# A change to a kernel

A Trainium2 kernel in raw Bass. Each change is traced through the code before it is run; then its result is given, and at the end why.

## The inputs

From the reference program:

~~~python
kernel_name = 'mk_conv_attn_hybrid_d4_conv_nchw128_r4_25f6aa'
~~~

The reference program's inputs, by name, type and shape:

~~~text
x: float32 [16, 32, 16, 16]
L0_conv_w_theta: float32 [4, 32]
L0_conv_w_phi: float32 [4, 32]
L0_conv_w_g: float32 [16, 32]
L0_conv_w_o: float32 [32, 16]
L0_conv_gamma: float32 [1]
L1_conv_gamma: float32 [32]
L1_conv_beta: float32 [32]
L1_conv_W_in: float32 [128, 32]
L1_conv_conv_w: float32 [64, 1, 4]
L1_conv_conv_b: float32 [64]
L1_conv_W_x: float32 [34, 64]
L1_conv_W_dt: float32 [64, 2]
L1_conv_b_dt: float32 [64]
L1_conv_A_log: float32 [64, 16]
L1_conv_D_skip: float32 [64]
L1_conv_W_out: float32 [32, 64]
L1_conv_W_p: float32 [32, 32]
L1_conv_b_p: float32 [32]
L1_conv_s1: float32 [1]
L1_conv_s2: float32 [1]
L2_attn_Wq: float32 [256, 32]
L2_attn_Wk: float32 [256, 32]
L2_attn_Wv: float32 [256, 32]
L2_attn_Wu: float32 [32, 256]
L2_attn_bu: float32 [32]
L2_ffn_router_w: float32 [32, 8]
L2_ffn_router_b: float32 [8]
L2_ffn_expert_w: float32 [8, 32, 32]
L2_ffn_expert_b: float32 [8, 32]
L3_attn_edge_index: int32 [2, 1048576]
L3_attn_edge_values: float32 [1048576]
L3_attn_positions: float32 [65536, 3]
L3_attn_qkv_w: float32 [32, 96]
L3_attn_qkv_b: float32 [96]
L3_attn_proj_w: float32 [32, 32]
L3_attn_proj_b: float32 [32]
L3_attn_gate_w: float32 [4, 1]
L3_attn_gate_b: float32 [4]
L3_ffn_ffn_w1: float32 [33, 19, 32, 128]
L3_ffn_ffn_b1: float32 [33, 19, 128]
L3_ffn_ffn_w2: float32 [33, 19, 128, 32]
L3_ffn_ffn_b2: float32 [33, 19, 32]
L3_ffn_wq: float32 [33, 19, 32, 32]
L3_ffn_wk: float32 [33, 19, 32, 32]
L3_ffn_wv: float32 [33, 19, 32, 32]
L3_ffn_wo: float32 [33, 19, 32, 32]
L3_ffn_attn_mask: bool [33, 19]
L3_ffn_ffn_mask: bool [33, 19]
~~~

## The kernel

This version passes the check below. Parts that the changes do not touch are left out, as marked.

~~~python
from contextlib import ExitStack
import concourse.bass as bass
from concourse import mybir
ALU = mybir.AluOpType
ACT = mybir.ActivationFunctionType
F32 = mybir.dt.float32
BF16 = mybir.dt.bfloat16
I32 = mybir.dt.int32
U32 = mybir.dt.uint32
U8 = mybir.dt.uint8
AX_X = mybir.AxisListType.X
P = 128
C = 32
G = P // C
J = 4
N = 256
NT = J * N
HALF = 512
B = G * J
def broadcast_rows(ap, rows):
    return bass.AP(ap.tensor, ap.offset, [[0, rows]] + [list(x) for x in ap.ap])
def hybrid_kernel(nc, a, out):
    with ExitStack() as ctx:
        def sb(name, shape, dt=F32):
            return ctx.enter_context(nc.sbuf_tensor(name, shape, dt))
        def sem(name):
            return ctx.enter_context(nc.semaphore(name))
        ps = ctx.enter_context(nc.psum_tensor("ps", [P, 8, HALF], F32))
        def bank(k, n=1):
            return ps[:, k:k + n, :].rearrange("p a b -> p (a b)")
# ... lines 31 to 38 left out
        X = sb("X", [P, NT])
# ... lines 40 to 64 left out
        S = 16
# ... lines 66 to 72 left out
        late = sb("late", [P, 32 * P])
# ... lines 74 to 76 left out
        work = sb("work", [P, 23 * NT])
        def area(at, n):
            return work[:, at * NT:(at + n) * NT]
# ... lines 80 to 121 left out
        older, upto, after = band[:, 0, :], band[:, 1, :], band[:, 2, :]
# ... lines 123 to 156 left out
        CHUNK = 16
        GW = CHUNK
        SYMBOL = 6
        SPACE = SYMBOL + 1
# ... lines 161 to 206 left out
        KN = C + 1
# ... lines 208 to 219 left out
        wgt = late[:, 0:BL * KN].rearrange("p (b k) -> p b k", k=KN)
        msk = late[:, 3 * P:3 * P + BL * KN].rearrange("p (b k) -> p b k", k=KN)
        gate3 = late[:, 6 * P:8 * P].rearrange("p (b k) -> p b k", k=C)
# ... lines 223 to 234 left out
        sm3 = sb("sm3", [P, 2, 32])
        NB, NOPS = a["L3_ffn_attn_mask"].shape
        STEPS = NB * NOPS
# ... lines 238 to 244 stand in the diff
        k4 = area(6, 1)
        v4 = area(7, 1)
        p4 = area(8, 1)[:, 0:HALF]
        pt4 = area(9, 1)[:, 0:HALF]
        y4 = area(10, 1)
        w4 = area(11, 1)[:, 0:4 * C].rearrange("p (k c) -> p k c", c=C)
        w1_4 = area(11, 1)[:, HALF:HALF + F]
        w2_4 = area(11, 1)[:, HALF + F:HALF + F + C]
        b1_4 = area(11, 1)[:, HALF + F + C:HALF + F + C + 1]
        b2_4 = area(11, 1)[:, HALF + F + C + 8:HALF + F + C + 9]
        h_t = area(12, 1)[0:C, 0:C]
# ... lines 256 to 279 stand in the diff
        step_chain = sem("step_chain")
        attn_chain = sem("attn_chain")
        ffn_pe = sem("ffn_pe")
        ffn_act = sem("ffn_act")
# ... lines 284 to 383 left out
        normed = sem("normed")
# ... lines 385 to 417 left out
        x_new = sem("x_new")
        stored = sem("stored")
# ... lines 420 to 451 left out
        def load_w2():
# ... lines 453 to 456 left out
            for g in range(G):
# ... lines 458 to 460 left out
                yield rb_row[0:1, g, :], a["L2_ffn_router_b"].rearrange("(o e) -> o e", o=1)
        def load_experts():
            for g in range(G):
                yield e_bd[C * g:C * g + C, g, :].rearrange("p (e c) -> p e c", e=E2), \
                    a["L2_ffn_expert_w"].rearrange("e d c -> d e c")
                yield eb_bd[E2 * g:E2 * g + E2, C * g:C * g + C], a["L2_ffn_expert_b"]
        n_ex = 16 * len(list(load_experts()))
        def load_w3():
# ... lines 469 to 471 left out
            for g in range(G):
                r = slice(C * g, C * g + C)
                yield w_q3[r, r], qkv[:, 0:C]
                yield w_k3[r, r], qkv[:, C:2 * C]
                yield w_p3[r, r], a["L3_attn_proj_w"]
                yield b_q3[r, :], col(qkv_b)[0:C, :]
                yield b_k3[r, :], col(qkv_b)[C:2 * C, :]
                yield b_p3[r, :], col(a["L3_attn_proj_b"])
                for h in range(H3):
                    c = slice(2 * C + hd * h, 2 * C + hd * h + hd)
                    yield w_v3[r, h, hd * h:hd * h + hd], qkv[:, c]
                h, c = g, slice(2 * C + hd * g, 2 * C + hd * g + hd)
                yield b_v3[C * h + hd * h:C * h + hd * h + hd, :], col(qkv_b)[c, :]
                yield gate_w3[r, :], broadcast_rows(a["L3_attn_gate_w"][h, :], C)
                yield gate_b3[r, :], broadcast_rows(a["L3_attn_gate_b"][h:h + 1], C)
        n_w3 = 16 * len(list(load_w3()))
        n_w2 = 16 * len(list(load_w2()))
# ... lines 489 to 512 stand in the diff
        def chained(eng, chain):
            count = [0]
            def link(ins):
                count[0] += 1
                ins.then_inc(chain, 1)
                eng.wait_ge(chain, count[0])
            return link
        def weigh_planes(eng, k, q):
            r = slice(CHUNK * q, CHUNK * (q + 1))
            return eng.tensor_tensor(plane_hot[k],
                                     col_hot[:, r, :].unsqueeze(2).to_broadcast([P, CHUNK, PLANES, C]),
                                     weighed[:, r, :].unsqueeze(3).to_broadcast([P, CHUNK, PLANES, C]),
# ... lines 525 to 531 left out
        def _(sp):
            sp.dma_start(X[:, :].rearrange("p (j n) -> p j n", j=J),
# ... lines 534 to 563 left out
            for i in range(J * S):
# ... lines 565 to 567 left out
                for v in range(2):
                    sp.dma_start(b_buf[i % 4][64 * v:64 * v + 64, :],
                                 broadcast_rows(b_dram[j, S * v + n, :], 64)).then_inc(b_in[i % 4], 16)
# ... lines 571 to 573 left out
            for k, name in enumerate(("attn_mask", "ffn_mask")):
                sp.dma_start(steps_u8[:, k * STEPS:(k + 1) * STEPS],
                             a["L3_ffn_" + name].rearrange("(o b) n -> o (b n)", o=1)).then_inc(dma_m, 16)
            active = sp.alloc_register("sp_active")
            hold(sp, ctrl_ready, 1)
            sp.reg_load(active, ctrl[0:1, 0:1])
            with sp.Fori(0, ROUNDS) as outer:
                with sp.If_ne(active, 0):
# ... lines 582 to 590 stand in the diff
                                        sp.dma_start(dst, src).then_inc(dma_fa, 16)
# ... lines 592 to 606 stand in the diff
            link = chained(pool, pool_chain)
            nc.gpsimd.memset(nat0[:, :, :], 0.0).then_inc(filled, 1)
            nc.gpsimd.memset(wo_nat[:, :], 0.0).then_inc(filled, 1)
            nc.gpsimd.iota(seg_place[:, :], pattern=[[8192, SEG]], base=1, channel_multiplier=0,
                           allow_small_or_imprecise_dtypes=True).then_inc(place_sb, 1)
            link(nc.gpsimd.memset(ident[:, :], 0.0))
            link(nc.gpsimd.affine_select(out=ident[:, :], in_=ident[:, :], compare_op=ALU.not_equal,
                                         fill=1.0, base=0, pattern=[[-1, P]], channel_multiplier=1))
            link(nc.gpsimd.memset(averager[:, :], 0.0))
# ... lines 616 to 626 stand in the diff
                                allow_small_or_imprecise_dtypes=True))
            ones = sum(1 << SYMBOL * k for k in range(PLANES - 1))
            for k, width in ((0, EF), (1, GW)):
                for g in range(G):
                    nc.gpsimd.memset(g_base[:, k, g:g + 1], float(C * width * g + 1 - ones))
            for g in range(G):
                r = slice(C * g, C * g + C)
                link(nc.gpsimd.iota(weight[r, :], pattern=[[0, 1]], base=127 + 2 - 16 * SPACE,
                                    channel_multiplier=SPACE))
                for k, width in ((0, EF), (1, GW)):
                    link(nc.gpsimd.iota(p_base[r, k:k + 1], pattern=[[0, 1]], base=0,
                                        channel_multiplier=width))
# ... lines 639 to 650 left out
            for h in range(G):
                r = slice(C * h, C * h + C)
                link(nc.gpsimd.affine_select(out=diag[r, :], in_=diag[r, :], compare_op=ALU.not_equal,
                                             fill=1.0, base=0, pattern=[[-1, C]], channel_multiplier=1))
# ... lines 655 to 670 left out
            nc.gpsimd.tensor_copy(pick_state[:, :, :, :],
                                  diag[0:BC, :].rearrange("p (v n) -> p n v", v=2).unsqueeze(3)
                                  .to_broadcast([BC, S, 2, 64])).then_inc(w_rows_sb, 1)
# ... lines 674 to 689 left out
            for g in range(G):
                r = slice(C * g, C * g + C)
                link(nc.gpsimd.affine_select(out=head_scale[r, :], in_=head_scale[r, :],
                                             compare_op=ALU.is_ge, fill=0.0, base=0,
                                             pattern=[[-8, H3]], channel_multiplier=1))
                link(nc.gpsimd.affine_select(out=head_scale[r, :], in_=head_scale[r, :],
                                             compare_op=ALU.is_ge, fill=0.0, base=7,
                                             pattern=[[8, H3]], channel_multiplier=-1))
# ... lines 698 to 700 left out
            nc.gpsimd.iota(rank[:, :], pattern=[[-1, E2]], base=E2, channel_multiplier=0,
                           allow_small_or_imprecise_dtypes=True).then_inc(filled, 1)
# ... lines 703 to 707 left out
            def gather(i, done=gathered):
                nc.gpsimd.indirect_dma_start(
                    out=hit[:, i // C, 0, i % C:i % C + 1], out_offset=None,
                    in_=a["L3_attn_edge_values"].rearrange("(e o) -> e o", o=1),
                    in_offset=bass.IndirectOffsetOnAxis(ap=tab_i[:, i:i + 1], axis=0)).then_inc(done, 16)
# ... lines 713 to 727 left out
            pool.wait_ge(x_new, 2 * 2)
# ... lines 729 to 733 left out
            with pool.If(more > 0):
                pool.wait_ge(gathered, 16 * 2 * C)
                with pool.Fori(0, EDGES // (P * GW)) as t:
# ... lines 737 to 741 left out
                    pool.sem_inc(loop_passed, 1)
# ... lines 743 to 752 left out
            def window_bands(u):
# ... lines 754 to 758 left out
                nc.gpsimd.tensor_tensor(dst[:, :, :, 0, :], src,
                                        upto.unsqueeze(1).unsqueeze(1).to_broadcast([P, 2, WT, C]), ALU.mult)
                nc.gpsimd.tensor_tensor(dst[:, :, 0:WT - 1, 1, :], src[:, :, 1:, :],
                                        after.unsqueeze(1).unsqueeze(1).to_broadcast([P, 2, WT - 1, C]),
# ... lines 763 to 776 left out
            for h in range(H3):
                for k, dst in ((0, wgt), (1, msk)):
                    nc.gpsimd.dma_start(dst[C * h:C * h + C, :, 0:C],
# ... lines 780 to 785 stand in the diff
            act.wait_ge(proj0, 1)
            nc.scalar.activation(theta, bank(0, 2), ACT.Copy).then_inc(theta_sb, 1)
            act.wait_ge(vb_ps, 1)
# ... lines 789 to 794 left out
            def link(ins):
                n_act[0] += 1
                ins.then_inc(act_chain, 1)
                act.wait_ge(act_chain, n_act[0])
            def inverse_root(dst, src, eps):
                link(nc.scalar.activation(dst, src, ACT.Ln, bias=eps[:, :]))
# ... lines 801 to 838 left out
            for j in range(J):
# ... lines 840 to 843 left out
                nc.scalar.activation(dtu[:, r], pre, ACT.Relu, bias=b_dt[:, :]).then_inc(dt_parts, 1)
            act.wait_ge(dt_parts, J)
            link(nc.scalar.activation(dt_act, dt_act, ACT.Exp, scale=-1.0))
            for j in range(J):
                r = slice(j * NT, (j + 1) * NT)
                nc.scalar.activation(dt_act[:, r], dt_act[:, r], ACT.Ln, bias=1.0).then_inc(dt_log, 1)
# ... lines 850 to 906 left out
            for h in range(H3):
                last = nc.scalar.activation(q3[:, :, h, :], bank(4, 2).rearrange("p (s q) -> p s q", q=C),
                                            ACT.Identity, bias=b_qh[:, h:h + 1],
                                            scale=head_scale[:, h:h + 1])
            last.then_inc(q3_sb, 1)
            for jp in range(2):
                act.wait_ge(v3_ps, jp + 1)
                nc.scalar.activation(v3[jp].rearrange("p (g n) -> p g n", g=G),
                                     bank(4 * jp, 4).rearrange("p (g n) -> p g n", g=G),
                                     ACT.Identity, bias=b_v3[:, :]).then_inc(v3_sb, 1)
            for jp in range(2):
                for j in (2 * jp, 2 * jp + 1):
                    act.wait_ge(s3_shift, j + 1)
                    nc.scalar.activation(s3[j % 2], s3[j % 2], ACT.Exp).then_inc(s3_exp, 1)
                for j in (2 * jp, 2 * jp + 1):
                    act.wait_ge(o3_ps, j + 1)
                    nc.scalar.activation(o3[:, j * N:(j + 1) * N], bank(4 * (j % 2))[:, 0:N],
                                         ACT.Copy).then_inc(o3_sb, 1)
            norm_steps(6, eps5)
            active = act.alloc_register("act_active")
            hold(act, ctrl_ready, 1)
            act.reg_load(active, ctrl[0:1, 0:1])
            with act.Fori(0, ROUNDS) as outer:
                with act.If_ne(active, 0):
# ... lines 931 to 938 stand in the diff
                                hold(act, attn_pe, ATTN_PE * i + 2)
                                nc.scalar.activation(v4.rearrange("p (g t) -> p g t", g=G), ps[:, 4:8, 0:N],
                                                     ACT.Copy).then_inc(attn_act, 1)
                                for b in range(B):
                                    hold(act, attn_dve, ATTN_DVE * i + 2 + 3 * b)
                                    for h in range(2):
                                        last = nc.scalar.activation(p4[:, h * N:(h + 1) * N],
                                                                    bank(0)[:, h * N:(h + 1) * N], ACT.Exp,
                                                                    bias=nm4[:, h:h + 1], scale=float(C) ** -0.5,
                                                                    accum_out=sm4[:, h:h + 1])
                                    last.then_inc(attn_act, 1)
                                hold(act, attn_pe, ATTN_PE * i + 2 + 3 * B)
                                nc.scalar.activation(y4, bank(2, 2), ACT.Copy).then_inc(attn_act, 1)
# ... lines 952 to 964 stand in the diff
        def _(dve):
            link = chained(dve, dve_chain)
            V = nc.vector
            EH = HALF
            def edges(first, end):
                for piece in range(first, end):
# ... lines 971 to 973 left out
                    at = slice(part * EH, (part + 1) * EH)
                    r_, c_ = e_row[:, c % 2, at], e_col[:, c % 2, at]
                    x_, u_, key = e_x[:, at], e_u[:, at], e_key[:, at]
                    link(V.tensor_tensor(x_, r_, c_, ALU.bitwise_xor))
                    V.scalar_tensor_tensor(u_, x_, 8.0, r_, ALU.mult, ALU.max)
                    V.scalar_tensor_tensor(key, r_, float(C), x_, ALU.mult, ALU.add).then_inc(e_used, 1)
# ... lines 980 to 983 left out
                    link(V.tensor_tensor(per(key), per(key),
                                         seg_place[:, :].unsqueeze(1).to_broadcast([P, EH // SEG, SEG]), ALU.add))
                    link(V.scalar_tensor_tensor(key, u_, float(N), key, ALU.is_lt, ALU.mult))
# ... lines 987 to 1023 left out
            for h in range(2):
                V.scalar_tensor_tensor(X[:, half(h)], bank(4 + h), gamma0[:, :], X[:, half(h)], ALU.mult,
                                       ALU.add).then_inc(x_new, 1)
            dve.wait_ge(x_new, 2)
# ... lines 1028 to 1039 left out
            def norm_half(k, h, dst):
                dve.wait_ge(rstd_sb, 2 * k - 1 + h)
                return V.tensor_tensor(dst[:, half(h)], bank(h), rstd[:, half(h)], ALU.mult)
# ... lines 1043 to 1051 left out
            for h in range(2):
                norm_half(1, h, xn).then_inc(x1_sb, 1)
# ... lines 1054 to 1094 left out
            def hot_rows(k, q):
                for s_ in range(CHUNK):
                    at = CHUNK * q + s_
# ... lines 1098 to 1201 left out
            for h in range(2):
                link(norm_half(2, h, xn))
                V.tensor_scalar(xn[:, half(h)], xn[:, half(h)], ln_g[:, :], ln_b[:, :], ALU.mult,
                                ALU.add).then_inc(normed, 1)
            for h in range(2):
                dve.wait_ge(wp_ps, h + 1)
                V.scalar_tensor_tensor(X[:, half(h)], bank(4 + h), b_p[:, :], X[:, half(h)], ALU.add,
                                       ALU.add).then_inc(x_new, 1)
            more = dve.value_load(over_i[0:1, 0:1], min_val=0, max_val=P)
            with dve.If(more > 0):
# ... lines 1212 to 1215 left out
                with dve.Fori(0, EDGES // (P * GW)) as t:
                    inside = [0]
                    def glink(ins):
# ... lines 1219 to 1221 left out
                        dve.sem_inc(loop_passed, 1)
# ... lines 1223 to 1243 left out
                    dve.sem_inc(gen_done, 1)
                    assert inside[0] == GEN, inside[0]
                table_indices(flink).then_inc(tab_dve, 1)
            def norm(k):
                for h in range(2):
                    norm_half(k, h, xn).then_inc(normed, 1)
            dve.wait_ge(filled, FILLED["alone"])
            for h in range(2):
                dve.wait_ge(rstd_sb, 2 * 3 - 1 + h)
                V.tensor_tensor(xpad[:, 2 * h:2 * h + 2, C:], bank(h).rearrange("p (j t) -> p j t", t=N),
                                rstd[:, half(h)].rearrange("p (j t) -> p j t", t=N), ALU.mult).then_inc(normed, 1)
# ... lines 1255 to 1292 left out
            for h in range(2):
                V.scalar_tensor_tensor(X[:, half(h)], bank(6 + h), b_u[:, :], X[:, half(h)], ALU.add,
                                       ALU.add).then_inc(x_new, 1)
# ... lines 1296 to 1339 left out
            for t in range(TT):
# ... lines 1341 to 1346 left out
                V.tensor_tensor(mix[t % 2].rearrange("p (e g c) -> p g e c", e=E2, g=G),
                                bank(4 + 2 * (t % 2), 2).rearrange("p (g e c) -> p g e c", g=G, c=C),
                                w.to_broadcast([P, G, E2, C]), ALU.mult).then_inc(ex_sb, 1)
            dve.wait_ge(y2_part, TT)
            for h in range(2):
                V.tensor_tensor(X[:, half(h)], X[:, half(h)], bank(2 + h), ALU.add).then_inc(x_new, 1)
# ... lines 1353 to 1366 left out
            def block_scores(j):
# ... lines 1368 to 1374 left out
                link(V.tensor_reduce(mx3[:, k, :], keys, AX_X, ALU.max))
                V.tensor_tensor(keys, keys, mx3[:, k, :].unsqueeze(2).to_broadcast([P, G * BL, KN]),
                                ALU.subtract).then_inc(s3_shift, 1)
            def block_probs(j):
# ... lines 1379 to 1382 left out
                link(V.tensor_reduce(sm3[:, k, :], keys, AX_X, ALU.add))
# ... lines 1384 to 1386 left out
                link(V.tensor_tensor(a_, keys[:, :, 0:C], mx3[:, k, :].unsqueeze(2)
                                     .to_broadcast([P, G * BL, C]), ALU.add))
                link(V.tensor_tensor(a_, a_, sm3[:, k, :].unsqueeze(2).to_broadcast([P, G * BL, C]), ALU.mult))
                four = a3[k].rearrange("p (b g k) -> p b g k", g=G, k=C)
                link(V.tensor_tensor(four, four, gate3[:, :, :].unsqueeze(2).to_broadcast([P, BL, G, C]),
# ... lines 1392 to 1398 left out
                for j in (2 * jp, 2 * jp + 1):
                    block_probs(j)
            dve.wait_ge(p3_ps, 1)
# ... lines 1402 to 1438 stand in the diff
                    ins.then_inc(chain, 1)
                    hold(dve, chain, base + done[0])
                return link_
            active = dve.alloc_register("dve_active")
            hold(dve, ctrl_ready, 1)
            dve.reg_load(active, ctrl[0:1, 0:1])
            with dve.Fori(0, ROUNDS) as outer:
                with dve.If_ne(active, 0):
# ... lines 1447 to 1454 stand in the diff
                                alink = counted(attn_chain, ATTN_LINKS * i, done)
                                hold(dve, attn_pe, ATTN_PE * i + 1)
                                V.tensor_copy(k4, bank(2, 2)).then_inc(attn_dve, 1)
                                for b in range(B):
                                    hold(dve, attn_pe, ATTN_PE * i + 3 + 3 * b)
                                    alink(V.tensor_reduce(mx4, bank(0).rearrange("p (h k) -> p h k", h=2), AX_X,
                                                          ALU.max))
                                    V.tensor_scalar(nm4, mx4, -float(C) ** -0.5, None, ALU.mult).then_inc(attn_dve, 1)
                                    hold(dve, attn_act, ATTN_ACT * i + 3 + b)
                                    alink(V.reciprocal(mx4, sm4))
                                    V.tensor_tensor(p4.rearrange("p (h k) -> p h k", h=2),
                                                    p4.rearrange("p (h k) -> p h k", h=2),
                                                    mx4.unsqueeze(2).to_broadcast([P, 2, N]),
                                                    ALU.mult).then_inc(attn_dve, 1)
                                    hold(dve, attn_pe, ATTN_PE * i + 4 + 3 * b)
                                    alink(V.tensor_copy(pt4, bank(1)))
                                    dve.sem_inc(attn_dve, 1)
                                hold(dve, attn_pe, ATTN_PE * i + 3 + 3 * B)
                                V.tensor_copy(h4, bank(0, 2)).then_inc(attn_dve, 1)
                                hold(dve, attn_dve, ATTN_DVE * i + 2 + 3 * B)
                                V.tensor_copy(mx4, nm4).then_inc(attn_chain, 1)
                                assert done[0] + 1 == ATTN_LINKS
# ... lines 1477 to 1496 stand in the diff
            def keep_warm(count, k):
                for _ in range(count):
                    T.matmul(bank(k), zero_bf[:, :], idle_bf[:, :], start=True, stop=True, skip_group_check=True)
# ... lines 1500 to 1506 left out
            for k in range(3):
                both_halves(2 * k, bd0[:, k, :], X).then_inc(proj0, 1)
# ... lines 1509 to 1527 left out
            for j in range(J):
                for h in range(2):
                    for q in range(2):
                        at = (2 * j + h) * N + q * P
# ... lines 1532 to 1697 left out
            for h in range(2):
                pe.wait_ge(normed, h + 1)
                one_half(4, bd0[:, 3, :], xn, h).then_inc(wp_ps, 1)
            def stream_norm(k, news, free):
                for h in range(2):
                    pe.wait_ge(x_new, 2 * news - 1 + h)
                    one_half(0, centerer[:, :], X, h).then_inc(centred, 1)
# ... lines 1705 to 1711 left out
            with pe.If(more > 0):
                pe.wait_ge(w2_sb, 1)
                with pe.Fori(0, EDGES // (P * GW)) as t:
                    pe.wait_ge(gen_slots, t + 1)
                    pe.sem_inc(loop_passed, 1)
# ... lines 1717 to 1723 left out
            pe.wait_ge(normed, 2 * 2)
# ... lines 1725 to 1797 left out
            pe.wait_ge(normed, 2 * 3)
# ... lines 1799 to 1836 left out
            pe.wait_ge(normed, 2 * 4)
# ... lines 1838 to 1848 left out
            def block_scores(j):
                k = j % 2
                for b in range(BL):
                    at = b % 2 * G * KN
# ... lines 1853 to 1883 left out
            def per_batch(k, weight, src):
                for g in range(G):
                    r = slice(C * g, C * g + C)
                    for h in range(2):
# ... lines 1888 to 1893 stand in the diff
            with pe.Fori(0, ROUNDS) as outer:
                with pe.If_ne(active, 0):
# ... lines 1896 to 1903 stand in the diff
                                per_batch(2, w4[:, 1, :], h4).then_inc(attn_pe, 1)
                                for g in range(G):
                                    r = slice(C * g, C * g + C)
                                    for t in range(TT):
                                        last = T.matmul(bank(4 + g)[:, t * C:(t + 1) * C], h4[r, t * P:(t + 1) * P],
                                                        w4[r, 2, :], start=True, stop=True)
                                last.then_inc(attn_pe, 1)
                                hold(pe, attn_act, ATTN_ACT * i + 2)
                                hold(pe, attn_dve, ATTN_DVE * i + 1)
                                for b in range(B):
# ... lines 1914 to 1920 left out
                                    hold(pe, attn_dve, ATTN_DVE * i + 3 + 3 * b)
# ... lines 1922 to 1927 left out
                                    hold(pe, attn_dve, ATTN_DVE * i + 4 + 3 * b)
# ... lines 1929 to 1933 left out
                                    last.then_inc(attn_pe, 1)
                                hold(pe, attn_act, ATTN_ACT * i + 3 + B)
                                per_batch(0, w4[:, 3, :], y4).then_inc(attn_pe, 1)
# ... lines 1937 to 1958 stand in the diff
                            pe.reg_load(active, ctrl[0:1, 0:1])
_INS = [
    'x', 'L0_conv_w_theta', 'L0_conv_w_phi', 'L0_conv_w_g',
# ... lines 1962 to 1973 left out
def kernel(**inputs):
# ... lines 1975 to 1980 left out
    for name in _INS:
        a = _np.ascontiguousarray(inputs[name])
        arrays[f"in_{name}"] = a
        aps[name] = nc.dram_tensor(f"in_{name}", a.shape, _mybir.dt.from_np(a.dtype), kind="ExternalInput").ap()
# ... lines 1985 to 1988 left out
~~~

## The check

Each version is built for the chip and then run in the instruction-level simulator with its race detector on. The run must end, and the outputs must be finite and agree with the reference within bounds. A version can fail by a data race, a semaphore race, a deadlock, NaN or inf, wrong values, a read of memory that it has not written, or a refusal by the build. The simulator fills memory that was never written with NaN and refuses most reads of bytes that still belong to an earlier tile.

## Change 1, to the kernel above

~~~diff
--- before.py
+++ after.py
@@ -238,7 +238,6 @@
         F = a["L3_ffn_ffn_w1"].shape[-1]
         ROUNDS = 6
         assert ROUNDS * ROUNDS >= NB
-        NONE = 64
         h4 = area(0, 1)
         hid = area(1, 4)
         q4 = area(5, 1)
@@ -256,24 +255,28 @@
         mx4 = area(12, 1)[:, 64:66]
         nm4 = area(12, 1)[:, 72:74]
         sm4 = area(12, 1)[:, 80:82]
+        x_out = area(13, 1)
+        h_col = area(12, 1)[0:C, 128:128 + C]
+        per_op = lambda t: t.rearrange("p (b o) -> p b o", o=NOPS)
         steps_u8 = late[0:1, 1024:1024 + 320].bitcast(U8)[:, 0:2 * STEPS]
-        steps_f = late[0:1, 1408:1408 + 2 * STEPS].rearrange("p (t o) -> p t o", o=NOPS)
-        picked = late[0:1, 2688:2688 + 2 * STEPS].rearrange("p (t o) -> p t o", o=NOPS)
-        ops_at = sb("ops_at", [1, NB])
-        ops_back = sb("ops_back", [1, NB])
+        steps_f = late[0:1, 1408:1408 + 2 * STEPS]
+        picked = per_op(steps_f[:, 0:STEPS])
+        codes = per_op(late[0:1, 2688:2688 + STEPS])
+        codes_left = per_op(late[0:1, 3328:3328 + STEPS])
+        ops_at = sb("ops_at", [1, NOPS], U32)
+        code_base = per_op(area(12, 1)[0:1, 256:256 + STEPS])
+        code_top = sb("code_top", [1, NB])
         best8 = sb("best8", [1, 8])
         best8_i = sb("best8_i", [1, 8], U32)
-        op_f = sb("op_f", [1, 1])
-        one_hot = sb("one_hot", [1, NB])
-        flags = sb("flags", [1, 2, NB])
-        open_ = sb("open_", [1, NB])
-        from_block = sb("from_block", [1, 1])
-        found = sb("found", [1, 1])
-        next_block = sb("next_block", [1, 1])
-        ctrl_f = sb("ctrl_f", [1, 4])
-        ctrl = sb("ctrl", [1, 4], I32)
+        code8 = sb("code8", [1, 8])
+        one_hot = sb("one_hot", [1, NOPS])
+        later = sb("later", [1, NB])
+        ctrl = sb("ctrl", [1, 1], I32)
         dma_fa = sem("dma_fa")
         dma_f = sem("dma_f")
+        dma_b1 = sem("dma_b1")
+        dma_g = sem("dma_g")
+        ffn_dve = sem("ffn_dve")
         dma_m = sem("dma_m")
         ctrl_ready = sem("ctrl_ready")
         loop_passed = sem("loop_passed")
@@ -489,24 +492,28 @@
         n_w0 = 16 * len(list(load_w0()))
         n_w1 = 16 * len(list(load_w1()))
         QM_BANK = (0, 2, 4, 0) + (4,) * 4
-        def step_weights(at, names, vectors):
-            for dst, name in names:
-                src = a["L3_ffn_" + name].rearrange("b o x y -> (b o) x y")[bass.ds(at, 1), :, :] \
-                    .rearrange("o x y -> (o x) y")
-                yield dst, src if src.shape[0] == P else broadcast_rows(src, G)
-            for dst, name in vectors:
-                src = a["L3_ffn_" + name].rearrange("b o x -> (b o) x")[bass.ds(at, 1), :] \
-                    .rearrange("o x -> x o")
-                yield dst, src if src.shape[0] == P else broadcast_rows(src, G)
+        def step_weight(dst, name, at, copies=G):
+            src = a["L3_ffn_" + name].rearrange("b o x y -> (b o) x y")[bass.ds(at, 1), :, :] \
+                .rearrange("o x y -> (o x) y")
+            return dst, src if copies == 1 else broadcast_rows(src, copies)
         def load_attention_step(at):
-            return step_weights(at, [(w4[:, k, :], name) for k, name in enumerate(("wq", "wk", "wv", "wo"))], [])
-        def load_feeding_step(at):
-            return step_weights(at, [(w1_4, "ffn_w1"), (w2_4, "ffn_w2")], [(b1_4, "ffn_b1"), (b2_4, "ffn_b2")])
+            for k, name in enumerate(("wq", "wk", "wv", "wo")):
+                yield step_weight(w4[:, k, :], name, at)
+        def step_vector(name, at, copies):
+            src = a["L3_ffn_" + name].rearrange("b o x -> (b o) x")[bass.ds(at, 1), :].rearrange("o x -> x o")
+            return src if copies == 1 else broadcast_rows(src, copies)
         N_STEP = 16 * 4
+        def step_flags(eng, active):
+            code = eng.snap(active, min_val=0, max_val=4 * STEPS + 3)
+            return code, code & 1, (code >> 1) & 1
         ATTN_PE = 3 + 3 * B
         ATTN_ACT = 3 + B
         ATTN_DVE = 2 + 3 * B
         FFN_PE = G + 1
+        FFN_ACT = 3
+        FIND, AFTER = 5, 3
+        LINKS = 2 + FIND + AFTER
+        FFN_DVE = 2
         def hold(eng, s_, value):
             eng.wait_ge(s_, value)
             eng.sem_inc(loop_passed, 1)
@@ -582,9 +589,8 @@
                     with sp.Fori(0, ROUNDS) as inner:
                         i = outer * ROUNDS + inner
                         with sp.If_ne(active, 0):
-                            attends = sp.value_load(ctrl[0:1, 1:2], min_val=0, max_val=1)
-                            feeds = sp.value_load(ctrl[0:1, 2:3], min_val=0, max_val=1)
-                            at = sp.value_load(ctrl[0:1, 3:4], min_val=0, max_val=STEPS - 1)
+                            code, attends, feeds = step_flags(sp, active)
+                            at = (STEPS - (code >> 2)).with_bounds(min_val=0, max_val=STEPS - 1)
                             with nc.allow_non_contiguous_dma("small biases"):
                                 with sp.If(attends > 0):
                                     for dst, src in load_attention_step(at):
@@ -592,15 +598,21 @@
                                 with sp.Else():
                                     sp.sem_inc(dma_fa, N_STEP)
                                 with sp.If(feeds > 0):
-                                    for dst, src in load_feeding_step(at):
-                                        sp.dma_start(dst, src).then_inc(dma_f, 16)
+                                    dst, src = step_weight(w1_4, "ffn_w1", at)
+                                    sp.dma_start(dst, src).then_inc(dma_f, 16)
+                                    sp.dma_start(b1_4, step_vector("ffn_b1", at, 1)).then_inc(dma_b1, 16)
+                                    dst, src = step_weight(w2_4, "ffn_w2", at, 1)
+                                    sp.dma_start(dst, src).then_inc(dma_g, 16)
+                                    sp.dma_start(b2_4, step_vector("ffn_b2", at, G)).then_inc(dma_g, 16)
                                 with sp.Else():
-                                    sp.sem_inc(dma_f, N_STEP)
+                                    sp.sem_inc(dma_f, 16)
+                                    sp.sem_inc(dma_b1, 16)
+                                    sp.sem_inc(dma_g, 32)
                             hold(sp, ctrl_ready, i + 2)
                             sp.reg_load(active, ctrl[0:1, 0:1])
             sp.wait_ge(x_new, 2 * 6)
             sp.dma_start(out.rearrange("(j g) c h w -> (g c) j (h w)", g=G),
-                         X[:, :].rearrange("p (j n) -> p j n", j=J)).then_inc(stored, 16)
+                         x_out.rearrange("p (j n) -> p j n", j=J)).then_inc(stored, 16)
             sp.wait_ge(stored, 16)
         @block.gpsimd
         def _(pool):
@@ -616,11 +628,9 @@
             for g in range(G):
                 link(nc.gpsimd.memset(averager[C * g:C * g + C, C * g:C * g + C], 1.0 / C))
             link(nc.gpsimd.memset(eps5[:, :], 1e-5))
-            link(nc.gpsimd.iota(ops_at[:, :], pattern=[[1, NB]], base=0, channel_multiplier=0,
-                                allow_small_or_imprecise_dtypes=True))
-            link(nc.gpsimd.iota(ops_back[:, :], pattern=[[-1, NB]], base=NONE, channel_multiplier=0,
-                                allow_small_or_imprecise_dtypes=True))
-            link(nc.gpsimd.memset(from_block[:, :], 0.0))
+            link(nc.gpsimd.iota(ops_at[:, :].bitcast(I32), pattern=[[1, NOPS]], base=0, channel_multiplier=0))
+            link(nc.gpsimd.iota(code_top[:, :], pattern=[[-4 * NOPS, NB]], base=4 * STEPS + 3,
+                                channel_multiplier=0, allow_small_or_imprecise_dtypes=True))
             link(nc.gpsimd.iota(seg_bits, pattern=[[256, SEG // 8], [0, 8]], base=1 << 30,
                                 channel_multiplier=0))
             link(nc.gpsimd.iota(rows_at[:, :], pattern=[[1, N]], base=0, channel_multiplier=0,
@@ -780,6 +790,8 @@
                                         bias_dram[k, :].rearrange("(b q c) -> q b c", b=BL, c=C)
                                         ).then_inc(bias_in, 16)
             pool.wait_ge(x_new, 2 * 3)
+            link(nc.gpsimd.iota(code_base, pattern=[[-4 * NOPS, NB], [-4, NOPS]], base=4 * STEPS,
+                                channel_multiplier=0, allow_small_or_imprecise_dtypes=True))
             nc.gpsimd.memset(k3, 0.0).then_inc(filled, 1)
         @block.scalar
         def _(act):
@@ -931,8 +943,7 @@
                     with act.Fori(0, ROUNDS) as inner:
                         i = outer * ROUNDS + inner
                         with act.If_ne(active, 0):
-                            attends = act.value_load(ctrl[0:1, 1:2], min_val=0, max_val=1)
-                            feeds = act.value_load(ctrl[0:1, 2:3], min_val=0, max_val=1)
+                            code, attends, feeds = step_flags(act, active)
                             with act.If(attends > 0):
                                 hold(act, attn_pe, ATTN_PE * i + 1)
                                 nc.scalar.activation(q4, bank(0, 2), ACT.Copy).then_inc(attn_act, 1)
@@ -952,13 +963,17 @@
                             with act.Else():
                                 act.sem_inc(attn_act, ATTN_ACT)
                             with act.If(feeds > 0):
-                                hold(act, dma_f, N_STEP * i + N_STEP)
-                                for g in range(G):
+                                hold(act, dma_b1, 16 * i + 16)
+                                for g in range(2):
                                     hold(act, ffn_pe, FFN_PE * i + g + 1)
                                     nc.scalar.activation(hid[:, g * NT:(g + 1) * NT], bank(2 * g, 2), ACT.Relu,
                                                          bias=b1_4).then_inc(ffn_act, 1)
+                                hold(act, ffn_pe, FFN_PE * i + G + 1)
+                                hold(act, step_chain, LINKS * i + 1)
+                                hold(act, dma_g, 32 * i + 32)
+                                nc.scalar.activation(h4, bank(0, 2), ACT.Identity, bias=b2_4).then_inc(ffn_act, 1)
                             with act.Else():
-                                act.sem_inc(ffn_act, G)
+                                act.sem_inc(ffn_act, FFN_ACT)
                             hold(act, ctrl_ready, i + 2)
                             act.reg_load(active, ctrl[0:1, 0:1])
         @block.vector
@@ -1402,37 +1417,33 @@
             for h in range(2):
                 V.scalar_tensor_tensor(X[:, half(h)], bank(2 + h), b_p3[:, :], X[:, half(h)], ALU.add,
                                        ALU.add).then_inc(x_new, 1)
-            for h in range(2):
-                link(norm_half(6, h, h4))
             dve.wait_ge(dma_m, 32)
-            link(V.tensor_copy(steps_f.rearrange("p t o -> p (t o)"), steps_u8))
+            link(V.tensor_copy(steps_f, steps_u8))
+            link(V.scalar_tensor_tensor(codes_left, per_op(steps_f[:, STEPS:]), 2.0, per_op(steps_f[:, 0:STEPS]),
+                                        ALU.mult, ALU.add))
+            link(V.scalar_tensor_tensor(codes, codes_left, 0.0, code_base, ALU.is_gt, ALU.mult))
+            link(V.tensor_tensor(codes, codes, codes_left, ALU.add))
+            link(V.tensor_copy(codes_left, codes))
             def find_step(link):
-                link(V.transpose(h_t, h4[0:C, 0:C]))
                 link(V.max(best8[:, :], h_t[0:1, 0:NOPS]))
                 link(V.max_index(best8_i[:, :], best8[:, :], h_t[0:1, 0:NOPS]))
-                link(V.tensor_copy(op_f[:, :], best8_i[:, 0:1]))
-                link(V.tensor_scalar(one_hot[:, :], ops_at[:, :], op_f[:, :], None, ALU.is_equal))
-                link(V.tensor_tensor(picked, steps_f, one_hot[:, 0:NOPS].unsqueeze(1)
-                                     .to_broadcast([1, 2 * NB, NOPS]), ALU.mult))
-                link(V.tensor_reduce(flags[:, :, :].rearrange("p k b -> p (k b)"), picked, AX_X, ALU.max))
-                link(V.tensor_tensor(open_[:, :], flags[:, 0, :], flags[:, 1, :], ALU.max))
-                link(V.tensor_scalar(one_hot[:, :], ops_at[:, :], from_block[:, :], None, ALU.is_ge))
-                link(V.tensor_tensor(open_[:, :], open_[:, :], one_hot[:, :], ALU.mult))
-                link(V.tensor_tensor(open_[:, :], open_[:, :], ops_back[:, :], ALU.mult))
-                link(V.tensor_reduce(found[:, :], open_[:, :], AX_X, ALU.max))
-                link(V.tensor_scalar(next_block[:, :], found[:, :], -1.0, float(NONE), ALU.mult, ALU.add))
-                link(V.tensor_scalar(one_hot[:, :], ops_at[:, :], next_block[:, :], None, ALU.is_equal))
-                link(V.tensor_tensor(flags[:, :, :], flags[:, :, :], one_hot[:, :].unsqueeze(1)
-                                     .to_broadcast([1, 2, NB]), ALU.mult))
-                link(V.tensor_reduce(ctrl_f[:, 1:3], flags[:, :, :], AX_X, ALU.max))
-                link(V.tensor_scalar(ctrl_f[:, 0:1], found[:, :], 0.0, None, ALU.is_gt))
-                link(V.scalar_tensor_tensor(ctrl_f[:, 3:4], next_block[:, :], float(NOPS), op_f[:, :],
-                                            ALU.mult, ALU.add))
-                link(V.tensor_scalar(ctrl_f[:, 3:4], ctrl_f[:, 3:4], float(STEPS - 1), None, ALU.min))
-                link(V.tensor_scalar(from_block[:, :], next_block[:, :], 1.0, None, ALU.add))
-                return V.tensor_copy(ctrl[:, :], ctrl_f[:, :])
-            FIND = 20
+                link(V.tensor_tensor(one_hot[:, :], ops_at[:, :], best8_i[:, 0:1].to_broadcast([1, NOPS]),
+                                     ALU.is_equal))
+                link(V.tensor_tensor(picked, codes_left, one_hot[:, :].unsqueeze(1)
+                                     .to_broadcast([1, NB, NOPS]), ALU.mult))
+                link(V.max(code8[:, :], picked.rearrange("p b o -> p (b o)")))
+                return V.tensor_copy(ctrl[:, :], code8[:, 0:1])
+            def drop_blocks(link):
+                link(V.tensor_scalar(later[:, :], code_top[:, :], code8[:, 0:1], None, ALU.is_lt))
+                link(V.tensor_tensor(codes_left, codes, later[:, :].unsqueeze(2).to_broadcast([1, NB, NOPS]),
+                                     ALU.mult))
+            link(norm_half(6, 0, h4))
+            link(V.transpose(h_t, h4[0:C, 0:C]))
             find_step(link).then_inc(ctrl_ready, 1)
+            norm_half(6, 1, h4).then_inc(normed, 1)
+            drop_blocks(link)
+            dve.wait_ge(normed, 2 * 4 + 1)
+            link(V.tensor_tensor(x_out, X[:, :], h4, ALU.add))
             def counted(chain, base, done):
                 def link_(ins):
                     done[0] += 1
@@ -1447,8 +1458,7 @@
                     with dve.Fori(0, ROUNDS) as inner:
                         i = outer * ROUNDS + inner
                         with dve.If_ne(active, 0):
-                            attends = dve.value_load(ctrl[0:1, 1:2], min_val=0, max_val=1)
-                            feeds = dve.value_load(ctrl[0:1, 2:3], min_val=0, max_val=1)
+                            code, attends, feeds = step_flags(dve, active)
                             ATTN_LINKS = 3 * B + 1
                             with dve.If(attends > 0):
                                 done = [0]
@@ -1477,20 +1487,33 @@
                             with dve.Else():
                                 dve.sem_inc(attn_dve, ATTN_DVE)
                                 dve.sem_inc(attn_chain, ATTN_LINKS)
-                            done = [1]
-                            slink = counted(step_chain, (FIND + 1) * i, done)
                             with dve.If(feeds > 0):
-                                hold(dve, dma_f, N_STEP * i + N_STEP)
+                                hold(dve, dma_b1, 16 * i + 16)
+                                for g in range(2, G):
+                                    hold(dve, ffn_pe, FFN_PE * i + g + 1)
+                                    V.tensor_scalar(hid[:, g * NT:(g + 1) * NT], bank(2 * g, 2), b1_4, 0.0, ALU.add,
+                                                    ALU.max).then_inc(ffn_dve, 1)
                                 hold(dve, ffn_pe, FFN_PE * i + G + 1)
-                                V.tensor_scalar(h4, bank(0, 2), b2_4, None, ALU.add).then_inc(step_chain, 1)
+                                hold(dve, dma_g, 32 * i + 32)
+                                V.tensor_scalar(h_col, bank(0)[0:C, 0:C], b2_4[0:C, :], None,
+                                                ALU.add).then_inc(step_chain, 1)
+                                hold(dve, step_chain, LINKS * i + 1)
+                                V.transpose(h_t, h_col).then_inc(step_chain, 1)
                             with dve.Else():
+                                dve.sem_inc(ffn_dve, FFN_DVE)
                                 dve.sem_inc(step_chain, 1)
-                            hold(dve, step_chain, (FIND + 1) * i + 1)
+                                V.transpose(h_t, h4[0:C, 0:C]).then_inc(step_chain, 1)
+                            hold(dve, step_chain, LINKS * i + 2)
+                            done = [2]
+                            slink = counted(step_chain, LINKS * i, done)
                             find_step(slink).then_inc(ctrl_ready, 1)
-                            assert done[0] == FIND + 1, done[0]
+                            drop_blocks(slink)
+                            hold(dve, ffn_act, FFN_ACT * i + FFN_ACT)
+                            slink(V.tensor_tensor(x_out, X[:, :], h4, ALU.add))
+                            assert done[0] == LINKS, done[0]
                             hold(dve, ctrl_ready, i + 2)
                             dve.reg_load(active, ctrl[0:1, 0:1])
-            V.tensor_tensor(X[:, :], X[:, :], h4, ALU.add).then_inc(x_new, 2)
+            V.memset(later[:, :], 0.0).then_inc(x_new, 2)
         @block.tensor
         def _(pe):
             T = nc.tensor
@@ -1888,6 +1911,7 @@
                         last = T.matmul(bank(k + h)[r, :], weight[r, :], src[r, h * HALF:(h + 1) * HALF],
                                         start=True, stop=True)
                 return last
+            pe.wait_ge(normed, 2 * 4 + 1)
             active = pe.alloc_register("pe_active")
             hold(pe, ctrl_ready, 1)
             pe.reg_load(active, ctrl[0:1, 0:1])
@@ -1896,8 +1920,7 @@
                     with pe.Fori(0, ROUNDS) as inner:
                         i = outer * ROUNDS + inner
                         with pe.If_ne(active, 0):
-                            attends = pe.value_load(ctrl[0:1, 1:2], min_val=0, max_val=1)
-                            feeds = pe.value_load(ctrl[0:1, 2:3], min_val=0, max_val=1)
+                            code, attends, feeds = step_flags(pe, active)
                             with pe.If(attends > 0):
                                 hold(pe, dma_fa, N_STEP * i + N_STEP)
                                 per_batch(0, w4[:, 0, :], h4)
@@ -1937,22 +1960,28 @@
                             with pe.Else():
                                 pe.sem_inc(attn_pe, ATTN_PE)
                             with pe.If(feeds > 0):
-                                keep_warm(14, 7)
-                                hold(pe, dma_f, N_STEP * i + N_STEP)
+                                keep_warm(4, 7)
+                                hold(pe, dma_f, 16 * i + 16)
                                 hold(pe, attn_dve, ATTN_DVE * i + ATTN_DVE)
+                                hold(pe, ffn_act, FFN_ACT * i)
                                 for g in range(G):
                                     r = slice(C * g, C * g + C)
                                     for h in range(2):
                                         last = T.matmul(bank(2 * g + h), w1_4[r, :], h4[r, h * HALF:(h + 1) * HALF],
                                                         start=True, stop=True)
                                     last.then_inc(ffn_pe, 1)
-                                for g in range(G):
-                                    hold(pe, ffn_act, G * i + g + 1)
+                                hold(pe, dma_g, 32 * i + 32)
+                                for g in (0, 2, 1, 3):
+                                    if g < 2:
+                                        hold(pe, ffn_act, FFN_ACT * i + g + 1)
+                                    else:
+                                        hold(pe, ffn_dve, FFN_DVE * i + g - 1)
                                     for h in range(2):
                                         last = T.matmul(bank(h)[C * g:C * g + C, :], w2_4,
                                                         hid[:, g * NT + h * HALF:g * NT + (h + 1) * HALF],
                                                         start=True, stop=True)
                                 last.then_inc(ffn_pe, 1)
+                                keep_warm(8, 7)
                             with pe.Else():
                                 pe.sem_inc(ffn_pe, FFN_PE)
                             hold(pe, ctrl_ready, i + 2)
~~~

### Trace

1. The hunks in order.
   - Step buffers: `x_out` is area 13. `h_col`, `code_base` and `h_t` are in area 12. `codes` and `codes_left` are in `late`. `ctrl` shrinks to one word. New semaphores are `dma_b1`, `dma_g` and `ffn_dve`.
   - Loaders: `step_weight`, `step_vector` and `step_flags`, with constants `FFN_ACT = 3`, `FFN_DVE = 2`, `LINKS = 10`.
   - SP: flags come from the register. FFN loads are split over `dma_f` (16), `dma_b1` (16) and `dma_g` (32). The store reads `x_out`.
   - Pool: new iotas for `ops_at`, `code_top` and `code_base`.
   - ACT: hidden groups 0 and 1, then `h4` from banks 0 and 1 with bias `b2_4`.
   - DVE: code search, hidden groups 2 and 3, `h_col`, `drop_blocks`, `x_out`.
   - PE: `normed` wait, new holds, down projections in order (0, 2, 1, 3), `keep_warm` on bank 7.

2. Does the code arithmetic select the same step? `code_base` at block b, op o is 4·(STEPS − NOPS·b − o). `codes` is (flags > 0)·`code_base` plus flags, where flags is attn + 2·ffn. The largest code for the chosen op is the earliest open block, and `at = STEPS - (code >> 2)` gives NOPS·b + o. For `drop_blocks`, `code_top` of block b is 4·(STEPS − NOPS·b) + 3, which is never below that block's own codes, so block b is dropped. Block b+1 has 4·(STEPS − NOPS·b − NOPS) + 3. With o ≤ NOPS − 1 the chosen code is larger by at least 1 + flags, so block b+1 stays. The selection is right, and code 0 means no step.

3. Do the small buffers overlap? `steps_u8` starts at 1024 and spans at most 320 words, to 1344. `steps_f` starts at 1408, and 2·STEPS words end at 2688 when STEPS is 640. `codes` ends at 3328 and `codes_left` at 3968, inside the 4096 columns. `picked` reuses the first half of `steps_f`, but only after both halves have been read through `link`. In area 12, `h_t` covers 0–31, the statistics 64–81, `h_col` 128–159, and `code_base` starts at 256. These are apart. Who uses areas 12 and 13 before this, and which DVE wait covers the `code_base` iota, stand in omitted lines. Nothing is claimed from them.

4. Is `ctrl` overwritten before every engine has loaded it? In a feeding step, DVE's search follows `ffn_pe` reaching 5i+5. That needs PE, ACT (through `ffn_act`) and SP (through the DMAs) to be inside step i, past their `reg_load`. An attention-only step likewise needs PE, ACT and SP. An active code has at least one flag, so no step skips both. This closes.

5. The PSUM order inside a feeding step, with i = 0. PE fills banks 0–7 and raises `ffn_pe` to 1, 2, 3, 4. ACT reads banks 0–1 and 2–3, raising `ffn_act` to 1 and 2. DVE reads banks 4–5 and 6–7, raising `ffn_dve` to 1 and 2. Down projection g=0 waits for `ffn_act` 1, so banks 0 and 1 have been read before they are overwritten. g=2 waits for `ffn_dve` 1, g=1 for `ffn_act` 2, g=3 for `ffn_dve` 2. The trailing `keep_warm(8, 7)` follows that last wait, so bank 7 has been read. The final inc sits on g=3, and the Trainium skill's TensorE page states that matmuls complete in program order, so one inc covers all four groups. At `ffn_pe` 5 DVE reads bank 0 for `h_col`. ACT waits for `hold(act, step_chain, LINKS * i + 1)`, so the two readers of bank 0 do not meet. This closes within the step.

6. Semaphore totals when a branch is skipped: `ffn_act` gets 3, `ffn_dve` 2, `ffn_pe` 5, `dma_f` 16, `dma_b1` 16, `dma_g` 32. They match the taken branch. `step_chain` in both branches gets one inc plus one from the transpose, then 5 from FIND (max, max_index, equal, multiply, max), 2 from drop and 1 from `x_out`, which is 10 = `LINKS`. FIND's last copy goes to `ctrl_ready`. The assert holds at `done` = 2+5+2+1 = 10. No deadlock shows in a first, middle or last trip.

7. What orders the end of ACT's last activation, `activation(h4, bank(0, 2), ACT.Identity, bias=b2_4)`, against step i+1? It raises `ffn_act` to 3i+3. DVE waits for that only at `hold(dve, ffn_act, FFN_ACT * i + FFN_ACT)`, which stands after `find_step(slink).then_inc(ctrl_ready, 1)`. The search input is `h_col`, which DVE takes from bank 0 itself, so `ctrl_ready` reaches i+2 with no dependence on ACT's activation.

8. SP leaves step i on `hold(sp, ctrl_ready, i + 2)` alone. If step i+1 feeds, it issues `sp.dma_start(b2_4, step_vector("ffn_b2", at, G))` at once. In step i ACT reads `b2_4` as its per-partition bias. The chain from that read to this DMA would have to pass through `ffn_act` 3i+3, and SP waits on no `ffn_act`. With i = 0: `ctrl_ready` 2 can be reached while ACT still waits on or runs the bias activation, and the DMA then writes the bytes it reads. Previously DVE read `b2_4` before its own search, so `ctrl_ready` covered it. This pair is unordered.

9. If step i+1 attends instead, PE does `hold(pe, dma_fa, ...)` and then `per_batch(0, w4[:, 0, :], h4)`. This reads `h4` and writes banks 0 and 1, while ACT in step i reads banks 0 and 1 and writes `h4`. The new `hold(pe, ffn_act, FFN_ACT * i)` exists, but only in the `feeds` branch, after the attention part. `dma_fa` comes from SP, which again knows only `ctrl_ready`. So `h4` is unordered, and so are the banks. The PSUM page of the Trainium skill requires engines to be kept apart by bank and quadrant.

10. Could timing hide both? A DMA costs about 2 µs, and the activation over 1024 columns about 1 µs, so the bytes may usually come out right. That is no semaphore order, and the check runs with a race detector. The accesses need a feeding step followed by another active step. A following step that feeds meets step 8, and one that attends meets step 9. The mask values are not printed, so such a succession is likely but not certain.

11. The end of the kernel: `x_out` is written through `slink`, or through `link` before the loop. DVE waits on it, and `memset(later)` then raises `x_new` by 2 before SP's store. That closes. `pe.wait_ge(normed, 2 * 4 + 1)` covers the second half of `h4` before the loop, and the first half precedes `ctrl_ready`.

12. Ranking: the unordered `b2_4` write and the unordered `h4`/bank 0–1 accesses come first, both from `ctrl_ready` no longer following the write of `h4`. Arithmetic, counts and shapes give no fault. The forecast is a data race, met at the first active step after a feeding one. What could spare it is masks that never produce that succession.

Verdict before the run: it fails with a data race (chance of passing: 22 in 100).

### Result

The version failed with a data race.

~~~text
RaceCondition: Single-core race (core 0)
WRITE(work) without proper synchronization with prior op READ(work) which is Activation instruction #213, but this WRITE is only synchronized with Activation instructions through #212. The current op is SDMA packets on HWDGE queue of SP (qSPDynamicHW) engines 0,1,2,3 (#293 on engine 0).
Prior Instruction I-2047 : ACT Activation out=[dt.float32@work_set:[[23552, 128], [1, 1024]]] in=[dt.float32@ps_set:[[4096, 128], [1, 1024]], dt.float32@work_set+11944:[[23552, 128], [1, 1]], 1, 0] func=ActivationFunctionType.Identity  update:S[ffn_act]++1
Current Instruction I-479 :  SP DMACopy out=[dt.float32@work_set+11944:[[23552, 128], [1, 1], [1, 1]], R64[SP_bcreg0_lo:SP_bcreg0_hi]] in=[dt.float32@in_L3_ffn_ffn_b2_set:R[SP_tmp_477][[0, 4], [1, 32], [1, 1]], R64[SP_bcreg0_lo:SP_bcreg0_hi]] queue=qSPDynamicHW mode=Copy oob_is_err=True cce_op=AluOpType.bypass single_packet=False ant_dge_precooked=False  update:S[dma_g]+=16
~~~

## Trying a fix

Step 8 found it: work+11944 is `b2_4`, column 11·1024+512+128+32+8 with F = 128. Activation #213 reads it; SP's `dma_g` copy is ordered only through #212. SP needs the previous `ffn_act` total. Step 9's attention path needs it on PE.

~~~diff
--- before.py
+++ after.py
@@ -604,4 +604,5 @@
                                     dst, src = step_weight(w2_4, "ffn_w2", at, 1)
                                     sp.dma_start(dst, src).then_inc(dma_g, 16)
+                                    hold(sp, ffn_act, FFN_ACT * i)
                                     sp.dma_start(b2_4, step_vector("ffn_b2", at, G)).then_inc(dma_g, 16)
                                 with sp.Else():
@@ -1924,4 +1925,5 @@
                             with pe.If(attends > 0):
                                 hold(pe, dma_fa, N_STEP * i + N_STEP)
+                                hold(pe, ffn_act, FFN_ACT * i)
                                 per_batch(0, w4[:, 0, :], h4)
                                 per_batch(2, w4[:, 1, :], h4).then_inc(attn_pe, 1)
~~~

After i steps `ffn_act` totals 3i on either branch, so both holds follow the previous bias activation and neither waits on the current step, which excludes a deadlock. PE's hold also puts ACT's skipped-branch increment, reached through `attn_pe`, after that activation. The early search and the overlap stay. The remaining risk is a second fault that the first race hid. Chance of passing: 79 in 100.

The patched version passed the check.

The run confirms that `hold(sp, ffn_act, FFN_ACT * i)` cures the reported fault in the simulator; the patched version was not run on a chip. The hold in PE's attention branch follows from step 9, but no run tested it alone, so it is not proven. The early search stays. What is given up is the overlap of a late bias activation with the next `ffn_b2` load or the next step's first attention matmuls.

## Why change 1 failed

The deciding rule is the message's: a DMA's write must be synchronized with an earlier read of the same bytes by another engine's instruction. Before the change DVE read `b2_4` itself, ahead of its own search, so `ctrl_ready` followed that read and SP needed no further wait.

The Trainium skill (SBUF page) gives DMA and engines separate ports, and DMA and ACT run independently, so on a chip nothing prevents the new bias landing under a late activation. Harm is possible though timing may hide it; not run.

The trace in hindsight. The forecast was right, by the cause the message names. Steps 7 and 8 decided it.

Step 3's "`codes` ends at 3328 and `codes_left` at 3968" stands under its own condition that STEPS is 640. The 320 words of `steps_u8` hold 2·STEPS bytes, so STEPS is at most 640 and a smaller value leaves the buffers apart too.

Step 9's second fault, PE's attention matmuls against ACT's `h4` write and bank 0–1 read, was not reported. The patched version adds `hold(pe, ffn_act, FFN_ACT * i)` there and so does not have it. Step 10's doubt is settled as far as step 8 needs: a `b2_4` load after a feeding step occurred.

To carry over. When a loop's last reader of a reloaded buffer moves to another engine, check that some wait ahead of the reload, be it the one that lets the loader into the next trip or one of its own, still follows that read, and check each consumer of the moved result likewise.
